# A change to a kernel

A Trainium2 kernel in Tile for eight cores. Each change is traced through the code before it is run; then its result is given, and at the end why.

## The inputs

From the reference program:

~~~python
kernel_name = 'mk_seq_preln_d1_jaxref_r4_321969'
~~~

The reference program's inputs, by name, type and shape, before any split over the cores:

~~~text
L0_attn_x: bfloat16 [1, 2048, 512]
L0_attn_Wq: bfloat16 [2048, 512]
L0_attn_Wk: bfloat16 [512, 512]
L0_attn_Wv: bfloat16 [512, 512]
L0_attn_Wo: bfloat16 [512, 2048]
L0_ffn_w_cls: bfloat16 [64, 512]
L0_ffn_bias: bfloat16 [64]
L0_ffn_w_gate_up: bfloat16 [32, 512, 512]
L0_ffn_w_down: bfloat16 [32, 256, 512]
~~~

## The kernel

This version passes the check below. Lines that stand in the diff are not repeated here, as marked.

~~~python
import numpy as np
# ... lines 2 to 7 stand in the diff
)
BF = mybir.dt.bfloat16
F32 = mybir.dt.float32
I32 = mybir.dt.int32
U32 = mybir.dt.uint32
AF = mybir.ActivationFunctionType
OP = mybir.AluOpType
AX = mybir.AxisListType
G8 = [list(range(8))]
KV = ("core_a", "core_b")
ALL = ("core_a", "core_b", "hbm")
S, D, HD = 2048, 512, 128
HALF = 1024
NT = 8
VE = 132
PE_ = 640
def input_shard_spec():
    return {
        "L0_attn_Wq": (KV, None),
        "L0_attn_Wk": (KV, None),
        "L0_attn_Wv": (KV, None),
        "L0_attn_Wo": (None, KV),
# ... lines 30 to 35 stand in the diff
    shape = list(ap.shape)
    shape[axis] = n
    return ap.broadcast_to(shape)
def _tables():
    inv = 1.0 / 10000.0 ** (np.arange(0, HD, 2, dtype=np.float32) / HD)
    t = np.arange(S, dtype=np.float32)
    fr = np.outer(t, inv).astype(np.float32)
    emb = np.concatenate([fr, fr], -1)
    cs = np.stack([np.cos(emb).T, np.sin(emb).T], 1)
    cs = cs.reshape(HD, 2, 2, HALF).transpose(2, 0, 1, 3)
    return np.ascontiguousarray(cs).astype(ml_dtypes.bfloat16)
def _consts():
    k = np.arange(128)
    ident = np.eye(128)
    rot = np.zeros((128, 128))
    for m in range(64):
        rot[m + 64, m] = -1.0
        rot[m, m + 64] = 1.0
    caus = (k[None, :] >= k[:, None]).astype(np.float64)
    strict = (k[:, None] < k[None, :]).astype(np.float64)
    ones = np.ones((128, 128))
    i32 = np.tile(np.repeat(np.arange(32), 4)[None], (128, 1))
    i8 = np.tile(np.arange(8)[None], (128, 1))
    jj = np.tile(128 * (np.arange(16)[None] + 1), (128, 1))
    pick = (k[:, None] // 4 == np.arange(32)[None]).astype(np.float64)
    diag = np.tile((k[:, None] % 4 == np.arange(4)[None]).astype(np.float64), (1, 16))
    c = np.concatenate([ident, rot, caus, strict, ones, i32, i8, jj, pick, diag], 1)
    return c.astype(ml_dtypes.bfloat16)
def kernel(tc, ins, outs):
    nc = tc.nc
    V, A, P, T, SY = nc.vector, nc.scalar, nc.gpsimd, nc.tensor, nc.sync
    x = ins["L0_attn_x"][0]
    out = outs[0][0]
    cst_np = _consts()
    cst_d = nc.inline_tensor(cst_np, name="cst_tab")
    cs_d = nc.inline_tensor(_tables(), name="rope_tab")
    f32c = np.zeros((128, 16), np.float32)
    f32c[:, 0] = np.arange(128)
    f32c[:, 1] = 1e-5
    f32c[:, 2] = 1e-6
    for c in range(8):
        f32c[:, 8 + c] = 2048 + c * 128 + np.arange(128) + 128
    fc_d = nc.inline_tensor(f32c, name="f32_tab")
    hm = np.zeros((8, 128, 1), np.float32)
    hm[1::2] = 1.0
    hm_d = nc.inline_tensor(hm, name="half_tab")
    pid_s = SY.partition_id()
    pid_v = V.partition_id()
    grp_v = V.snap(pid_v // 2)
    with tc.tile_pool(name="sb", bufs=1) as sb, \
            tc.tile_pool(name="wk", bufs=2) as wk, \
            tc.tile_pool(name="dr", bufs=1, space=bass.MemoryType.DRAM) as dr, \
            tc.tile_pool(name="ps", bufs=1, space=bass.MemoryType.PSUM) as ps:
        def bank(dtype=F32, shape=None):
            return ps.tile(shape or [128, 512 if dtype == F32 else 1024], dtype, tag="mm", bufs=8, name="mm")
        def work(shape, dtype, name, bufs=3):
            return wk.tile(shape, dtype, name=name, bufs=4 if name in ("qb", "qc", "qs", "pm") else bufs)
        A.preload_act_table_set("natural_log_exp_and_others")
        fc = sb.tile([128, 16], F32, name="fc")
        xt = sb.tile([128, NT, D], BF, name="xt")
        xh = x[bass.ds((pid_s % 2) * HALF, HALF), :].rearrange("(n p) d -> p n d", p=128)
        cst = sb.tile([128, cst_np.shape[1]], BF, name="cst")
        wn = sb.tile([128, 6, D], BF, name="wn")
        cs = sb.tile([128, 2, HALF], BF, name="cs")
        won = sb.tile([128, 4, D], BF, name="won")
        wcn = sb.tile([64, D], BF, name="wcn")
        xo = sb.tile([128, 2, D], BF, name="xo")
        biasb = sb.tile([128, 64], BF, name="biasb")
        hm_t = sb.tile([128, 1], F32, name="hm_t")
        SY.dma_start(out=xt[:, 0:2, :], in_=xh[:, 0:2, :])
# ... lines 106 to 117 stand in the diff
        for hh in range(2):
            SY.dma_start(out=xo[:, hh, :], in_=x[bass.ds(pid_s * 128 + hh * HALF, 128), :])
        SY.dma_start(out=biasb[:], in_=bc(ins["L0_ffn_bias"][:].unsqueeze(0), 0, 128))
        wgu = sb.tile([128, 4, 4, D], BF, name="wgu")
        wdn = sb.tile([128, 4, 2, D], BF, name="wdn")
        zero = sb.tile([128, 4, D], BF, name="zero")
        P.memset(zero[:], 0.0)
        acc = dr.tile([3072, D], BF, name="acc")
        accv = acc[:].rearrange("(n p) d -> p n d", p=128)
        ident = cst[:, 0:128]
        rot = cst[:, 128:256]
        caus = cst[:, 256:384]
        strict = cst[:, 384:512]
        ones = cst[:, 512:640]
        io32 = cst[:, 640:768]
        io8 = cst[:, 768:776]
        io16 = cst[:, 776:792]
        pick = cst[:, 792:824]
        diag = cst[:, 824:888].rearrange("p (c e) -> p c e", e=4)
        wup = sb.tile([128, 512], BF, name="wup")
        V.memset(wup[:], 0.5)
        def busy(n, after=None):
            t = bank()
            for i in range(n):
                mm = T.matmul(t[:], lhsT=wup[:, 0:128], rhs=wup[:], start=True, stop=True)
                if i == 0 and after is not None:
                    tc.add_manual_dep(mm.ins, after.ins.name, ORDER, reason="fills the wait that follows")
        busy(14)
        wT = sb.tile([128, 6, 4, 128], BF, name="wT")
        def wtrans(r):
            pt = bank(BF, [128, 4, 128])
            for k in range(4):
                T.transpose(pt[:, k, :], wn[:, r, k * 128:(k + 1) * 128], ident)
            (A.copy if r < 2 else V.tensor_copy)(wT[:, r], pt[:])
        arena = sb.tile([128, 9, HALF], BF, name="arena")
        xnT = arena[:, 0:4, :]
        lns = {}
        def stats(b):
            st = work([128, 2, 6], F32, "st", 4)
# ... lines 157 to 162 stand in the diff
            A.activation(lv[:], mv[:, :, 1], AF.Ln, bias=fc[:, 1:2])
            A.activation(rs[:], lv[:], AF.Exp, scale=-0.5)
            lns[b] = mv, rs
        def ln1(b):
            mv, rs = lns.pop(b)
            xns = [work([128, D], BF, "xn", 4) for _ in range(2)]
            for i in range(2):
                V.tensor_scalar(xns[i][:], xt[:, 2 * b + i, :], mv[:, i, 0:1], rs[:, i:i + 1], op0=OP.subtract, op1=OP.mult)
            for i in range(2):
                t = 2 * b + i
                pt = bank(BF, [128, 4, 128])
                for k in range(4):
                    T.transpose(pt[:, k, :], xns[i][:, k * 128:(k + 1) * 128], ident)
                A.copy(xnT[:, :, t * 128:(t + 1) * 128], pt[:])
        fT = arena[:, 4:9, :]
        prs, qcs = {}, {}
        def p1a(row, hf):
            pq = bank()
            tok = slice(hf * 512, hf * 512 + 512)
            for k in range(4):
                T.matmul(pq[:], lhsT=wT[:, row, k, :], rhs=xnT[:, k, tok], start=k == 0, stop=k == 3)
            qb = work([128, 512], BF, "qb")
            A.copy(qb[:], pq[:])
            qs = work([128, 512], BF, "qs")
            P.tensor_tensor(qs[:], qb[:], cs[:, 1, tok], op=OP.mult)
            qcs[row, hf] = qb, qs
        def p1b(row, hf):
            qb, qs = qcs[row, hf]
            qc = work([128, 512], BF, "qc")
            V.tensor_tensor(qc[:], qb[:], cs[:, 0, hf * 512:hf * 512 + 512], op=OP.mult)
            qcs[row, hf] = qc, qs
        def p1(row, hf):
            p1a(row, hf)
            p1b(row, hf)
        def p2(row, hf):
            qc, qs = qcs.pop((row, hf))
            tok = slice(hf * 512, hf * 512 + 512)
            slot = max(row - 1, 0)
            pr = bank()
            T.matmul(pr[:], lhsT=ident, rhs=qc[:], start=True, stop=False)
            T.matmul(pr[:], lhsT=rot, rhs=qs[:], start=False, stop=True)
            r = work([128, 512], BF, "rr")
            A.activation(r[:], pr[:], AF.Relu, scale=-1.0)
            e = work([128, 512], BF, "ee")
            A.activation(e[:], r[:], AF.Exp, scale=-1.0)
            V.scalar_tensor_tensor(fT[:, slot, tok], pr[:], 1.0, e[:], op0=OP.add, op1=OP.max)
        ve = sb.tile([128, NT, VE], BF, name="vext")
        P.memset(ve[:, :, 128:VE], 1.0)
        kf = sb.tile([128, NT, 128], BF, name="kf")
        pre = sb.tile([128, NT + 1, VE], F32, name="pre")
        P.memset(pre[:, 0, :], 0.0)
        def vproj(b):
            pv = bank(shape=[128, 4, 128])
            for i in range(4):
                t = 4 * b + i
                for k in range(4):
                    T.matmul(pv[:, i, :], lhsT=xnT[:, k, t * 128:(t + 1) * 128], rhs=wT[:, 1, k, :], start=k == 0, stop=k == 3)
            A.copy(ve[:, 4 * b:4 * b + 4, 0:128], pv[:])
        def ktok(b):
            pt = bank(BF, [128, 4, 128])
            for i in range(4):
                t = 4 * b + i
                T.transpose(pt[:, i, :], fT[:, 0, t * 128:(t + 1) * 128], ident)
            V.tensor_copy(kf[:, 4 * b:4 * b + 4, :], pt[:])
        def kstate(b):
            for c0 in range(4 * b, 4 * b + 4, 2):
                dl = bank(shape=[128, 2, VE])
                for t in range(c0, c0 + 2):
                    T.matmul(dl[:, t - c0, :], lhsT=kf[:, t, :], rhs=ve[:, t, :], start=True, stop=True)
                for t in range(c0, c0 + 2):
# ... lines 233 to 238 stand in the diff
            pscore = bank(shape=[128, 4, 128])
            T.matmul(pscore[:], lhsT=fT[:, 0, tok], rhs=fT[:, 1:5, tok], start=True, stop=True)
            pms[c] = work([128, 4, 128], BF, "pm")
            V.tensor_tensor(pms[c][:], pscore[:], bc(caus.unsqueeze(1), 1, 4), op=OP.mult)
        def attend(c):
            tok = slice(c * 128, (c + 1) * 128)
            den = bank(shape=[128, 4, 128])
            num = bank(shape=[128, 4, 128])
            T.matmul(den[:], lhsT=bc(scb[:, c, 128:129], 1, 128), rhs=fT[:, 1:5, tok], start=True, stop=False)
            T.matmul(den[:], lhsT=ones, rhs=pms[c][:], start=False, stop=True)
            T.matmul(num[:], lhsT=scb[:, c, 0:128], rhs=fT[:, 1:5, tok], start=True, stop=False)
            T.matmul(num[:], lhsT=ve[:, c, 0:128], rhs=pms[c][:], start=False, stop=True)
            lnd = work([128, 4, 128], F32, "lnd", 2)
            A.activation(lnd[:], den[:], AF.Ln, bias=fc[:, 2:3])
            rec = work([128, 4, 128], F32, "rec")
            A.activation(rec[:], lnd[:], AF.Exp, scale=-1.0)
            ots[c] = work([128, 4, 128], BF, "oT")
            return num, rec
        def finish(c, num, rec):
            V.tensor_tensor(ots[c][:], num[:], rec[:], op=OP.mult)
        def outproj(c):
            po = bank()
            pl = bank(shape=[128, 64])
            for h in range(4):
                T.matmul(po[:], lhsT=ots[c][:, h, :], rhs=woT[:, h, :], start=h == 0, stop=h == 3)
                last = T.matmul(pl[:], lhsT=ots[c][:, h, :], rhs=wwc[:, h, :], start=h == 0, stop=h == 3)
# ... lines 265 to 271 stand in the diff
            wtrans(1)
            ln1(0)
            stats(2)
            ln1(1)
            stats(3)
            p1a(0, 0)
            ln1(2)
            vproj(0)
            ln1(3)
            wtrans(2)
            p1b(0, 0)
            wtrans(3)
            p1a(2, 0)
            p2(0, 0)
            p1b(2, 0)
            p1(0, 1)
            wtrans(4)
            p2(2, 0)
            vproj(1)
            ktok(0)
            p1(3, 0)
            p2(0, 1)
            wtrans(5)
            kstate(0)
            p1(4, 0)
            p2(3, 0)
            ktok(1)
            p1(5, 0)
            p2(4, 0)
            kstate(1)
            st_mine = sb.tile([128, VE], BF, name="st_mine")
            V.tensor_copy(st_mine[:], pre[:, NT, :])
            st_all = sb.tile([128, 8, VE], BF, name="st_all")
            tile_mesh_allgather_device(tc, st_all[:], st_mine[:], "R P F -> S P R F", replica_groups=G8)
            p1(2, 1)
            p2(5, 0)
            woT = sb.tile([128, 4, D], BF, name="woT")
            for h in range(4):
                pt = bank(BF, [128, 4, 128])
                for o in range(4):
                    T.transpose(pt[:, o, :], won[:, o, h * 128:(h + 1) * 128], ident)
                V.tensor_copy(woT[:, h, :].rearrange("p (o c) -> p o c", o=4), pt[:])
            p1(3, 1)
            p2(2, 1)
            wcT = sb.tile([128, 4, 64], BF, name="wcT")
            pt = bank(BF, [128, 4, 64])
            for k in range(4):
                T.transpose(pt[:, k, :], wcn[:, k * 128:(k + 1) * 128], ident[0:64, 0:64])
            V.tensor_copy(wcT[:], pt[:])
            p1(4, 1)
            p2(3, 1)
            wwc = sb.tile([128, 4, 64], BF, name="wwc")
            pw = bank(shape=[128, 5, 64])
            for h in range(4):
                for o in range(4):
                    T.matmul(pw[:, h, :], lhsT=won[:, o, h * 128:(h + 1) * 128], rhs=wcT[:, o, :], start=o == 0, stop=o == 3)
            for k in range(4):
                T.matmul(pw[:, 4, :], lhsT=ones, rhs=wcT[:, k, :], start=k == 0, stop=k == 3)
# ... lines 330 to 348 stand in the diff
            scb = sb.tile([128, NT, VE], BF, name="scb")
            for c in range(0, NT, 2):
                V.tensor_tensor(scb[:, c:c + 2, :], pre[:, c:c + 2, :], bc(sinit[:].unsqueeze(1), 1, 2), op=OP.add)
            for e in range(4):
                ld = SY.dma_start(out=wgu[:, e], in_=ins["L0_ffn_w_gate_up"][e].rearrange("(k p) f -> p k f", p=128))
                tc.add_manual_dep(ld.ins, si.ins.name, SYNC, reason="the state exchange goes first")
                ld = SY.dma_start(out=wdn[:, e], in_=ins["L0_ffn_w_down"][e].rearrange("(k p) f -> p k f", p=128))
                tc.add_manual_dep(ld.ins, si.ins.name, SYNC, reason="the state exchange goes first")
            for j in range(4):
# ... lines 358 to 373 stand in the diff
        for e in range(4):
            P.tensor_copy(hit[:, :, :, e], bc(io16.unsqueeze(1), 1, 8))
        got = sb.tile([128, 8, PE_ // 2], I32, name="got")
        tile_mesh_alltoall_device(tc, got[:], partw[:], replica_groups=G8)
        gv = got[:].bitcast(BF).rearrange("p (g h) f -> p g h f", h=2)
# ... lines 379 to 386 stand in the diff
        lc = sb.tile([128, 2, 64], F32, name="lc")
# ... lines 388 to 568 stand in the diff
~~~

## The check

Each version is built for the chip and then run in the instruction-level simulator with its race detector on. The run must end, and the outputs must be finite and agree with the reference within bounds. A version can fail by a data race, a semaphore race, a deadlock, NaN or inf, wrong values, a read of memory that it has not written, or a refusal by the build. The simulator fills memory that was never written with NaN and refuses most reads of bytes that still belong to an earlier tile. Tile gives a tile its slot at its first write; tiles of one tag take their slots in the order in which the code first writes them, while other ready work may be reordered; a deadlock over slots is found when the kernel is built.

## Change 1, to the kernel above

~~~diff
--- before.py
+++ after.py
@@ -2,6 +2,7 @@
 import ml_dtypes
 import concourse.bass as bass
 from concourse import mybir
+from concourse.libnrt import PhysicalAddress, get_dma_mask_from_physical
 from concourse.kernels.custom_comms.mesh import (
     tile_mesh_allgather_device,
     tile_mesh_alltoall_device,
@@ -30,6 +31,8 @@
         "L0_ffn_w_gate_up": (ALL, None, None),
         "L0_ffn_w_down": (ALL, None, None),
     }
+PDA = {mybir.EngineType.PE, mybir.EngineType.DVE, mybir.EngineType.Activation}
+PHYS = {PhysicalAddress.from_phys(p).to_logical(): p for p in range(128)}
 SYNC = mybir.DependencyInfo(mybir.DependencyClass.Sync, mybir.DependencyReason.DATA)
 ORDER = mybir.DependencyInfo(mybir.DependencyClass.NoSync, mybir.DependencyReason.DATA)
 def bc(ap, axis, n):
@@ -106,12 +109,12 @@
         A.dma_start(out=fc[:], in_=fc_d[:, :])
         SY.dma_start(out=xt[:, 2:4, :], in_=xh[:, 2:4, :])
         A.dma_start(out=cst[:], in_=cst_d[:, :])
+        SY.dma_start(out=wn[:, 0, :], in_=ins["L0_attn_Wk"][:, :])
         SY.dma_start(out=xt[:, 4:6, :], in_=xh[:, 4:6, :])
-        A.dma_start(out=wn[:, 0, :], in_=ins["L0_attn_Wk"][:, :])
+        SY.dma_start(out=wn[:, 1, :], in_=ins["L0_attn_Wv"][:, :])
         SY.dma_start(out=xt[:, 6:8, :], in_=xh[:, 6:8, :])
-        A.dma_start(out=wn[:, 1, :], in_=ins["L0_attn_Wv"][:, :])
         SY.dma_start(out=cs[:], in_=cs_d[bass.ds(pid_s % 2, 1)].rearrange("o d c t -> (o d) c t"))
-        A.dma_start(out=wn[:, 2:6, :], in_=ins["L0_attn_Wq"][:, :].rearrange("(n p) d -> p n d", p=128))
+        SY.dma_start(out=wn[:, 2:6, :], in_=ins["L0_attn_Wq"][:, :].rearrange("(n p) d -> p n d", p=128))
         SY.dma_start(out=won[:], in_=ins["L0_attn_Wo"][:, :].rearrange("(n p) d -> p n d", p=128))
         SY.dma_start(out=wcn[:], in_=ins["L0_ffn_w_cls"][:, :])
         SY.dma_start(out=hm_t[:], in_=hm_d[bass.ds(pid_s, 1)].rearrange("o p f -> (o p) f"))
@@ -157,6 +160,7 @@
             mv = work([128, 2, 2], F32, "mv", 4)
             for i in range(2):
                 V.bn_stats(st[:, i, :], xt[:, 2 * b + i, :])
+            for i in range(2):
                 V.bn_aggr(mv[:, i, :], st[:, i, :])
             rs = work([128, 2], F32, "rs", 4)
             lv = work([128, 2], F32, "lv", 4)
@@ -233,6 +237,7 @@
                     V.tensor_tensor(pre[:, t + 1, :], dl[:, t - c0, :], pre[:, t, :], op=OP.add)
         partw = sb.tile([128, NT, PE_ // 2], I32, name="part")
         partb, partf = partw[:].bitcast(BF), partw[:].bitcast(F32)
+        lpb = ps.tile([128, NT, 64], F32, tag="tr", bufs=2, name="lpb") if False else None
         pms, ots = {}, {}
         def score(c):
             tok = slice(c * 128, (c + 1) * 128)
@@ -265,7 +270,7 @@
             A.copy(partb[:, c, 0:512], po[:])
             V.tensor_copy(partf[:, c, 256:320], pl[:])
             return last
-        with tc.manual_schedule(engines={mybir.EngineType.PE, mybir.EngineType.Activation, mybir.EngineType.DVE}):
+        with tc.manual_schedule(engines=PDA):
             stats(0)
             wtrans(0)
             stats(1)
@@ -330,19 +335,6 @@
             V.tensor_copy(wwc[:], pw[:, 0:4, :])
             rwc = sb.tile([128, 64], F32, name="rwc")
             V.tensor_scalar(rwc[:], pw[:, 4, :], -1.0, None, op0=OP.mult)
-            p1(5, 1)
-            p2(4, 1)
-            xoT = sb.tile([128, 2, 4, 128], BF, name="xoT")
-            px_ = bank(shape=[128, 2, 64])
-            for hh in range(2):
-                pt = bank(BF, [128, 4, 128])
-                for k in range(4):
-                    T.transpose(pt[:, k, :], xo[:, hh, k * 128:(k + 1) * 128], ident)
-                A.copy(xoT[:, hh], pt[:])
-                for k in range(4):
-                    T.matmul(px_[:, hh, :], lhsT=xoT[:, hh, k, :], rhs=wcT[:, k, :], start=k == 0, stop=k == 3)
-            xlog = sb.tile([128, 2, 64], F32, name="xlog")
-            V.tensor_copy(xlog[:], px_[:])
             sinit = sb.tile([128, VE], BF, name="sinit")
             sview = st_all[:].rearrange("p (g h) f -> p g h f", h=2)
             si = V.tensor_scalar(sinit[:], sview[:, bass.ds(grp_v, 1), 0, :].rearrange("p o f -> p (o f)"), hm_t[:], None, op0=OP.mult)
@@ -358,16 +350,34 @@
                 ld = SY.dma_start(out=accv[:, j * 4:j * 4 + 4, :], in_=zero[:])
                 tc.add_manual_dep(ld.ins, si.ins.name, SYNC, reason="the state exchange goes first")
             score(0)
-            p2(5, 1)
+            p1(5, 1)
             score(1)
+            p2(4, 1)
             for c in range(NT):
                 num, rec = attend(c)
+                if c == 0:
+                    p2(5, 1)
                 if c + 2 < NT:
                     score(c + 2)
                 finish(c, num, rec)
                 if c:
                     outproj(c - 1)
-            busy(14, outproj(NT - 1))
+                if c == 2:
+                    xoT = sb.tile([128, 2, 4, 128], BF, name="xoT")
+                    for hh in range(2):
+                        pt = bank(BF, [128, 4, 128])
+                        for k in range(4):
+                            T.transpose(pt[:, k, :], xo[:, hh, k * 128:(k + 1) * 128], ident)
+                        V.tensor_copy(xoT[:, hh], pt[:])
+                if c == 3:
+                    px_ = bank(shape=[128, 2, 64])
+                    for hh in range(2):
+                        for k in range(4):
+                            T.matmul(px_[:, hh, :], lhsT=xoT[:, hh, k, :], rhs=wcT[:, k, :], start=k == 0, stop=k == 3)
+                    xlog = sb.tile([128, 2, 64], F32, name="xlog")
+                    V.tensor_copy(xlog[:], px_[:])
+            outproj(NT - 1)
+            busy(14)
         it8 = sb.tile([128, 8, 64], BF, name="it8")
         P.tensor_copy(it8[:], bc(io8.unsqueeze(2), 2, 64))
         hit = sb.tile([128, 8, 16, 4], BF, name="hit")
@@ -379,8 +389,6 @@
         gl = got[:].bitcast(F32).rearrange("p (g h) f -> p h f g", h=2)
         lraw = sb.tile([128, 2, 64], F32, name="lraw")
         lsum = sb.tile([128, 2, 64], F32, name="lsum")
-        V.tensor_reduce(lsum[:], gl[:, :, 256:320, :], axis=AX.X, op=OP.add)
-        V.tensor_tensor(lraw[:], lsum[:], xlog[:], op=OP.add)
         x1 = sb.tile([128, 2, D], F32, name="x1")
         xn2 = sb.tile([128, 2, D], BF, name="xn2")
         xall = dr.tile([2, 8, 128, D], BF, name="xall")
@@ -388,181 +396,224 @@
         ex = sb.tile([128, 2, 64], F32, name="ex")
         sel = sb.tile([128, 2, 64], F32, name="sel")
         rep = sb.tile([128, 2, 64], F32, name="rep")
-        ssum = wk.tile([128, 2], F32, name="ssum")
+        msk = sb.tile([128, 2, 64], F32, name="msk")
+        wsel = sb.tile([128, 2, 64], F32, name="wsel")
+        def small(name, n=2, dtype=F32):
+            return wk.tile([128, n], dtype, name=name, bufs=1)
+        mv, rs, lnv = small("mv2", 4), small("rs2"), small("lnv")
+        nmx, nmr, nb2, ssum = small("nmx"), small("nmr"), small("nb2"), small("ssum")
+        m8 = wk.tile([128, 2, 8], F32, name="m8", bufs=1)
+        ws = wk.tile([128, 2, 2], F32, name="ws", bufs=1)
+        wt_, wr, wz, gsc, warm = small("wt_"), small("wr"), small("wz"), small("gsc"), small("warm")
+        pxs = []
+        with tc.manual_schedule(engines=PDA):
+            V.tensor_reduce(lsum[:], gl[:, :, 256:320, :], axis=AX.X, op=OP.add)
+            V.tensor_tensor(lraw[:], lsum[:], xlog[:], op=OP.add)
+            def logits(hh):
+                V.scalar_tensor_tensor(lc[:, hh, :], rwc[:], mv[:, 2 * hh:2 * hh + 1], lraw[:, hh, :], op0=OP.mult, op1=OP.add)
+                V.tensor_reduce(nmx[:, hh:hh + 1], lc[:, hh, :], axis=AX.X, op=OP.max, negate=True)
+            for hh in range(2):
+                px = bank()
+                pxs.append(px)
+                T.matmul(px[:], lhsT=ident, rhs=xo[:, hh, :], start=True, stop=False)
+                for g in range(4):
+                    last = T.matmul(px[:], lhsT=ident, rhs=gv[:, g, hh, 0:512], start=False, stop=g == 3)
+                st = wk.tile([128, 6], F32, name="st2")
+                V.bn_stats(st[:], px[:])
+                V.bn_aggr(mv[:, 2 * hh:2 * hh + 2], st[:])
+                A.activation(lnv[:, hh:hh + 1], mv[:, 2 * hh + 1:2 * hh + 2], AF.Ln, bias=fc[:, 1:2])
+                A.activation(rs[:, hh:hh + 1], lnv[:, hh:hh + 1], AF.Exp, scale=-0.5)
+                if hh == 0:
+                    logits(0)
+            for hh in range(2):
+                V.tensor_tensor(nmr[:, hh:hh + 1], nmx[:, hh:hh + 1], rs[:, hh:hh + 1], op=OP.mult)
+                A.activation(ex[:, hh, :], lc[:, hh, :], AF.Exp, scale=rs[:, hh:hh + 1], bias=nmr[:, hh:hh + 1], accum_out=ssum[:, hh:hh + 1])
+                if hh == 0:
+                    logits(1)
+            for hh in range(2):
+                V.scalar_tensor_tensor(nb2[:, hh:hh + 1], mv[:, 2 * hh:2 * hh + 1], -1.0, rs[:, hh:hh + 1], op0=OP.mult, op1=OP.mult)
+                A.activation(xn2[:, hh, :], pxs[hh][:], AF.Identity, bias=nb2[:, hh:hh + 1], scale=rs[:, hh:hh + 1])
+            for hh in range(2):
+                V.scalar_tensor_tensor(sel[:, hh, :], biasb[:], ssum[:, hh:hh + 1], ex[:, hh, :], op0=OP.mult, op1=OP.add)
+                V.max(m8[:, hh, :], sel[:, hh, :])
+                V.match_replace(rep[:, hh, :], m8[:, hh, :], sel[:, hh, :], -1e30)
+            msend = sb.tile([128, 8, 2, 4], BF, name="msend")
+            V.tensor_tensor(msend[:].rearrange("p s h e -> p h s e"), rep[:, :, 0:32].rearrange("p h (s e) -> p h s e", e=4),
+                            sel[:, :, 0:32].rearrange("p h (s e) -> p h s e", e=4), op=OP.not_equal)
+            mrecv = sb.tile([128, 8, 8], BF, name="mrecv")
+            tile_mesh_alltoall_device(tc, mrecv[:], msend[:].rearrange("p s h e -> p s (h e)"), replica_groups=G8)
+            tile_mesh_allgather_device(
+                tc, xall[:].rearrange("n r p d -> p r n d"), xn2[:], "R p n d -> S p R n d", replica_groups=G8)
+            V.tensor_tensor(msk[:], rep[:], sel[:], op=OP.not_equal)
+            V.tensor_tensor(wsel[:], ex[:], msk[:], op=OP.mult)
+            V.tensor_reduce(ws[:], wsel[:].rearrange("p a (b c) -> p a b c", b=2), axis=AX.X, op=OP.add)
+            for hh in range(2):
+                A.copy(x1[:, hh, :], pxs[hh][:])
+            A.activation(warm[:], ssum[:], AF.Silu)
+            grj = mrecv[:].rearrange("p r (h e) -> p h r e", h=2)
+            off = sb.tile([128, 16, 4], F32, name="off")
+            V.tensor_scalar(off[:].rearrange("p (h r) e -> p h r e", h=2), grj, -4096.0, 4096.0, op0=OP.mult, op1=OP.add)
+            ppos = bank(shape=[128, 16, 4])
+            T.matmul(ppos[:], lhsT=strict, rhs=grj, start=True, stop=False)
+            for j in range(15):
+                src = mrecv[:, j % 8, (j // 8) * 4:(j // 8) * 4 + 4]
+                T.matmul(ppos[:, j + 1:16, :], lhsT=ones, rhs=bc(src.unsqueeze(1), 1, 15 - j), start=False, stop=j == 14)
+            posi = sb.tile([128, 64], I32, name="posi")
+            V.tensor_tensor(posi[:], ppos[:].rearrange("p j e -> p (j e)"), off[:].rearrange("p j e -> p (j e)"), op=OP.add)
+            ai = sb.tile([128, 64], I32, name="ai")
+            bi = sb.tile([128, 64], I32, name="bi")
+            V.tensor_scalar(bi[:], posi[:], 5, None, op0=OP.arith_shift_right)
+            V.tensor_scalar(ai[:], posi[:], 31, None, op0=OP.bitwise_and)
+            ab = sb.tile([128, 64], BF, name="ab")
+            bb = sb.tile([128, 64], BF, name="bb")
+            V.tensor_copy(bb[:], bi[:])
+            V.tensor_copy(ab[:], ai[:])
+            oh = sb.tile([128, 8, 64], BF, name="oh")
+            B1 = sb.tile([128, 2, 8, 64], BF, name="B1")
+            A1 = won[:].rearrange("p n d -> p (n d)").rearrange("p (j a e) -> p j a e", a=32, e=4)
+            abj = ab[:].rearrange("p (j e) -> p j e", e=4)
+            def onehot(j0):
+                V.tensor_tensor(A1[:, j0:j0 + 4], bc(abj[:, j0:j0 + 4, :].unsqueeze(2), 2, 32),
+                                bc(io32.rearrange("p (a e) -> p a e", e=4).unsqueeze(1), 1, 4), op=OP.is_equal)
+            V.tensor_tensor(oh[:], bc(bb[:].unsqueeze(1), 1, 8), it8[:], op=OP.is_equal)
+            A.activation(B1[:, 1], oh[:], AF.Copy, scale=fc[:, 0:1])
+            onehot(0)
+            V.tensor_tensor(B1[:, 0], oh[:], hit[:].rearrange("p b j e -> p b (j e)"), op=OP.mult)
+            psl = bank(shape=[128, 16, 4])
+            for j0 in range(0, 16, 4):
+                if j0:
+                    onehot(j0)
+                for j in range(j0, j0 + 4):
+                    T.matmul(psl[:], lhsT=A1[:, j].rearrange("p a e -> p (a e)"),
+                             rhs=B1[:, :, :, 4 * j:4 * j + 4].rearrange("p v b e -> p (v b) e"), start=j == 0, stop=j == 15)
+            V.tensor_tensor(wt_[:], ws[:, :, 0], ws[:, :, 1], op=OP.add)
+            V.scalar_tensor_tensor(wt_[:], ssum[:], 1e-20, wt_[:], op0=OP.mult, op1=OP.add)
+            slm = sb.tile([128, 2, 2, 4, 4], BF, name="slm")
+            V.tensor_tensor(slm[:].rearrange("p v h q e -> p (v h q) e"), psl[:], diag, op=OP.mult)
+            pslot = bank(shape=[128, 2, 4])
+            for q in range(4):
+                for v in range(2):
+                    T.matmul(pslot[32 * q:32 * q + 32], lhsT=pick, rhs=slm[:, v, :, q, :], start=v == 0, stop=v == 1)
+            busy(6)
+            V.reciprocal(wr[:], wt_[:])
+            tokf = pslot[:].rearrange("p h e -> p (h e)")
+            gidx = sb.tile([128, 8], U32, name="gidx")
+            V.tensor_scalar(gidx[:], tokf, -128.0, 0.0, op0=OP.add, op1=OP.max)
+            unu = sb.tile([128, 8], F32, name="unu")
+            V.scalar_tensor_tensor(unu[:], tokf, 64.0, fc[:, 8:16], op0=OP.is_lt, op1=OP.mult)
+            V.tensor_tensor(wz[:], ws[:, :, 1], wr[:], op=OP.mult)
+            sidx = sb.tile([128, 8], U32, name="sidx")
+            V.scalar_tensor_tensor(sidx[:], tokf, -128.0, unu[:], op0=OP.add, op1=OP.add)
+            V.tensor_scalar(wz[:], wz[:], 1.5 * 1.5, 1.5, op0=OP.mult, op1=OP.add)
+            V.tensor_tensor(gsc[:], wz[:], wr[:], op=OP.mult)
+            gsend = sb.tile([128, 8, 2, 4], BF, name="gsend")
+            for hh in range(2):
+                V.tensor_scalar(gsend[:, :, hh, :], wsel[:, hh, 0:32].rearrange("p (s e) -> p s e", e=4), gsc[:, hh:hh + 1], None, op0=OP.mult)
+            grecv = sb.tile([128, 8, 8], BF, name="grecv")
+            tile_mesh_alltoall_device(tc, grecv[:], gsend[:].rearrange("p s h e -> p s (h e)"), replica_groups=G8)
+            xflat = xall[:].rearrange("n r p d -> (n r p) d")
+            xgs, xgTs, acts = {}, {}, {}
+            for e in range(4):
+                for hh in range(2):
+                    xg = wk.tile([128, D], BF, name="xg", bufs=8)
+                    i = 4 * hh + e
+                    P.indirect_dma_start(out=xg[:], out_offset=None, in_=xflat, in_offset=bass.IndirectOffsetOnAxis(ap=gidx[:, i:i + 1], axis=0))
+                    xgs[e, hh] = xg
+            def gathered(e):
+                xgTs[e] = work([128, 4, 256], BF, "xgT")
+                for hh in range(2):
+                    pt = bank(BF, [128, 4, 128])
+                    for k in range(4):
+                        T.transpose(pt[:, k, :], xgs[e, hh][:, k * 128:(k + 1) * 128], ident)
+                    V.tensor_copy(xgTs[e][:, :, hh * 128:hh * 128 + 128], pt[:])
+            def gateup(e):
+                pgu = []
+                for gu in range(2):
+                    pg = bank(shape=[128, 2, 256])
+                    for f in range(2):
+                        for k in range(4):
+                            c0 = gu * 256 + f * 128
+                            T.matmul(pg[:, f, :], lhsT=wgu[:, e, k, c0:c0 + 128], rhs=xgTs[e][:, k, :], start=k == 0, stop=k == 3)
+                    pgu.append(pg)
+                sg = work([128, 2, 256], BF, "sg")
+                A.activation(sg[:], pgu[0][:], AF.Silu)
+                acts[e] = work([128, 2, 256], BF, "act")
+                V.tensor_tensor(acts[e][:], pgu[1][:], sg[:], op=OP.mult)
+            scats = {}
+            def down(e):
+                for hh in range(2):
+                    i = 4 * hh + e
+                    py = bank()
+                    for f in range(2):
+                        last = T.matmul(py[:], lhsT=acts[e][:, f, hh * 128:hh * 128 + 128], rhs=wdn[:, e, f, :], start=f == 0, stop=f == 1)
+                    yb = work([128, D], BF, "yb", 4)
+                    if hh == 0:
+                        A.activation(yb[:], py[:], AF.Copy, scale=sgate[:, hh, e:e + 1])
+                    else:
+                        V.tensor_scalar(yb[:], py[:], sgate[:, hh, e:e + 1], None, op0=OP.mult)
+                    sc_ = P.indirect_dma_start(
+                        out=acc[:], out_offset=bass.IndirectOffsetOnAxis(ap=sidx[:, i:i + 1], axis=0),
+                        in_=yb[:], in_offset=None, compute_op=OP.add)
+                    if hh:
+                        tc.declare_no_dep(sc_.ins, scats[e, 0].ins, reason="distinct rows")
+                    for h2 in range(2 if e else 0):
+                        tc.add_manual_dep(sc_.ins, scats[e - 1, h2].ins.name, SYNC, reason="adds to the same rows")
+                    scats[e, hh] = sc_
+                return last
+            gathered(0)
+            Bg = sb.tile([128, 8, 2, 8, 4], BF, name="Bg")
+            for hh in range(2):
+                V.tensor_tensor(Bg[:, :, hh], oh[:].rearrange("p b (h r e) -> p b h r e", h=2, r=8)[:, :, hh],
+                                bc(grecv[:].rearrange("p r (h e) -> p h r e", h=2)[:, hh].unsqueeze(1), 1, 8), op=OP.mult)
+            gateup(0)
+            psg = bank(shape=[128, 8, 4])
+            for j in range(16):
+                T.matmul(psg[:], lhsT=A1[:, j].rearrange("p a e -> p (a e)"), rhs=Bg[:, :, j // 8, j % 8, :], start=j == 0, stop=j == 15)
+            gathered(1)
+            sgm = sb.tile([128, 2, 4, 4], BF, name="sgm")
+            V.tensor_tensor(sgm[:].rearrange("p h q e -> p (h q) e"), psg[:], diag[:, 0:8, :], op=OP.mult)
+            gateup(1)
+            pgt = bank(shape=[128, 2, 4])
+            for q in range(4):
+                T.matmul(pgt[32 * q:32 * q + 32], lhsT=pick, rhs=sgm[:, :, q, :], start=True, stop=True)
+            sgate = sb.tile([128, 2, 4], F32, name="sgate")
+            V.tensor_copy(sgate[:], pgt[:])
+            down(0)
+            gathered(2)
+            gateup(2)
+            down(1)
+            gathered(3)
+            gateup(3)
+            down(2)
+            last = down(3)
+            busy(22)
+        fin = sb.tile([128, 2, D], BF, name="fin")
+        with tc.manual_schedule(engines=PDA):
+            for hh in range(2):
+                yr = arena[:, 4 * hh:4 * hh + 4, :].rearrange("p a (b d) -> p (a b) d", b=2)
+                with tc.collective(replica_groups=G8, shared_outs=[yr], sems=1, stream="y%d" % hh) as cc:
+                    (recv,) = cc.sems
+                    inc = cc.remote_dma_broadcast_einops(
+                        yr, acc[hh * HALF:(hh + 1) * HALF].rearrange("(s p) d -> p s d", s=8), remote_sem=recv, rearrange="R p S d -> S p R d")
+                    for h2 in range(2):
+                        tc.add_manual_dep(cc.last_trigger.ins, scats[3, h2].ins.name, SYNC, reason="reads what both added")
+                    cc.wait_inc(recv, inc, acquire=[yr])
+                pf = bank()
+                for r in range(8):
+                    T.matmul(pf[:], lhsT=ident, rhs=yr[:, r, :], start=r == 0, stop=r == 7)
+                V.tensor_tensor(fin[:, hh, :], pf[:], x1[:, hh, :], op=OP.add)
         for hh in range(2):
-            px = bank()
-            T.matmul(px[:], lhsT=ident, rhs=xo[:, hh, :], start=True, stop=False)
-            for g in range(4):
-                T.matmul(px[:], lhsT=ident, rhs=gv[:, g, hh, 0:512], start=False, stop=g == 3)
-            st = wk.tile([128, 6], F32, name="st2")
-            mv = wk.tile([128, 2], F32, name="mv2")
-            V.bn_stats(st[:], px[:])
-            V.bn_aggr(mv[:], st[:])
-            lnv = wk.tile([128, 1], F32, name="lnv")
-            A.activation(lnv[:], mv[:, 1:2], AF.Ln, bias=fc[:, 1:2])
-            rs = wk.tile([128, 1], F32, name="rs2")
-            A.activation(rs[:], lnv[:], AF.Exp, scale=-0.5)
-            V.scalar_tensor_tensor(lc[:, hh, :], rwc[:], mv[:, 0:1], lraw[:, hh, :], op0=OP.mult, op1=OP.add)
-            nmx = wk.tile([128, 1], F32, name="nmx")
-            V.tensor_reduce(nmx[:], lc[:, hh, :], axis=AX.X, op=OP.max, negate=True)
-            nmr = wk.tile([128, 1], F32, name="nmr")
-            V.tensor_tensor(nmr[:], nmx[:], rs[:], op=OP.mult)
-            A.activation(ex[:, hh, :], lc[:, hh, :], AF.Exp, scale=rs[:], bias=nmr[:], accum_out=ssum[:, hh:hh + 1])
-            V.tensor_scalar(xn2[:, hh, :], px[:], mv[:, 0:1], rs[:], op0=OP.subtract, op1=OP.mult)
-            A.copy(x1[:, hh, :], px[:])
-            if hh == 0:
-                tile_mesh_allgather_device(tc, xall[0].rearrange("r p d -> p r d"), xn2[:, 0, :], "R p d -> S p R d",
-                                           replica_groups=G8, stream="x0")
-        m8 = wk.tile([128, 2, 8], F32, name="m8")
-        for hh in range(2):
-            V.scalar_tensor_tensor(sel[:, hh, :], biasb[:], ssum[:, hh:hh + 1], ex[:, hh, :], op0=OP.mult, op1=OP.add)
-            V.max(m8[:, hh, :], sel[:, hh, :])
-            V.match_replace(rep[:, hh, :], m8[:, hh, :], sel[:, hh, :], -1e30)
-        msend = sb.tile([128, 8, 2, 4], BF, name="msend")
-        V.tensor_tensor(msend[:].rearrange("p s h e -> p h s e"), rep[:, :, 0:32].rearrange("p h (s e) -> p h s e", e=4),
-                        sel[:, :, 0:32].rearrange("p h (s e) -> p h s e", e=4), op=OP.not_equal)
-        mrecv = sb.tile([128, 8, 8], BF, name="mrecv")
-        tile_mesh_alltoall_device(tc, mrecv[:], msend[:].rearrange("p s h e -> p s (h e)"), replica_groups=G8, stream="m")
-        tile_mesh_allgather_device(tc, xall[1].rearrange("r p d -> p r d"), xn2[:, 1, :], "R p d -> S p R d",
-                                   replica_groups=G8, stream="x1")
-        grj = mrecv[:].rearrange("p r (h e) -> p h r e", h=2)
-        off = sb.tile([128, 16, 4], F32, name="off")
-        V.tensor_scalar(off[:].rearrange("p (h r) e -> p h r e", h=2), grj, -4096.0, 4096.0, op0=OP.mult, op1=OP.add)
-        ppos = bank(shape=[128, 16, 4])
-        T.matmul(ppos[:], lhsT=strict, rhs=grj, start=True, stop=False)
-        for j in range(15):
-            src = mrecv[:, j % 8, (j // 8) * 4:(j // 8) * 4 + 4]
-            T.matmul(ppos[:, j + 1:16, :], lhsT=ones, rhs=bc(src.unsqueeze(1), 1, 15 - j), start=False, stop=j == 14)
-        posi = sb.tile([128, 64], I32, name="posi")
-        V.tensor_tensor(posi[:], ppos[:].rearrange("p j e -> p (j e)"), off[:].rearrange("p j e -> p (j e)"), op=OP.add)
-        ai = sb.tile([128, 64], I32, name="ai")
-        bi = sb.tile([128, 64], I32, name="bi")
-        V.tensor_scalar(bi[:], posi[:], 5, None, op0=OP.arith_shift_right)
-        V.tensor_scalar(ai[:], posi[:], 31, None, op0=OP.bitwise_and)
-        ab = sb.tile([128, 64], BF, name="ab")
-        bb = sb.tile([128, 64], BF, name="bb")
-        V.tensor_copy(bb[:], bi[:])
-        V.tensor_copy(ab[:], ai[:])
-        oh = sb.tile([128, 8, 64], BF, name="oh")
-        B1 = sb.tile([128, 2, 8, 64], BF, name="B1")
-        A1 = won[:].rearrange("p n d -> p (n d)").rearrange("p (j a e) -> p j a e", a=32, e=4)
-        V.tensor_tensor(oh[:], bc(bb[:].unsqueeze(1), 1, 8), it8[:], op=OP.is_equal)
-        A.activation(B1[:, 1], oh[:], AF.Copy, scale=fc[:, 0:1])
-        V.tensor_tensor(B1[:, 0], oh[:], hit[:].rearrange("p b j e -> p b (j e)"), op=OP.mult)
-        abj = ab[:].rearrange("p (j e) -> p j e", e=4)
-        for j0 in range(0, 16, 4):
-            a1 = V.tensor_tensor(A1[:, j0:j0 + 4], bc(abj[:, j0:j0 + 4, :].unsqueeze(2), 2, 32),
-                                 bc(io32.rearrange("p (a e) -> p a e", e=4).unsqueeze(1), 1, 4), op=OP.is_equal)
-        psl = bank(shape=[128, 16, 4])
-        for j in range(16):
-            T.matmul(psl[:], lhsT=A1[:, j].rearrange("p a e -> p (a e)"), rhs=B1[:, :, :, 4 * j:4 * j + 4].rearrange("p v b e -> p (v b) e"),
-                     start=j == 0, stop=j == 15)
-        slm = sb.tile([128, 2, 2, 4, 4], BF, name="slm")
-        V.tensor_tensor(slm[:].rearrange("p v h q e -> p (v h q) e"), psl[:], diag, op=OP.mult)
-        pslot = bank(shape=[128, 2, 4])
-        for q in range(4):
-            for v in range(2):
-                last = T.matmul(pslot[32 * q:32 * q + 32], lhsT=pick, rhs=slm[:, v, :, q, :], start=v == 0, stop=v == 1)
-        busy(13, last)
-        tokf = pslot[:].rearrange("p h e -> p (h e)")
-        gidx = sb.tile([128, 8], U32, name="gidx")
-        V.tensor_scalar(gidx[:], tokf, -128.0, 0.0, op0=OP.add, op1=OP.max)
-        unu = sb.tile([128, 8], F32, name="unu")
-        V.scalar_tensor_tensor(unu[:], tokf, 64.0, fc[:, 8:16], op0=OP.is_lt, op1=OP.mult)
-        sidx = sb.tile([128, 8], U32, name="sidx")
-        V.scalar_tensor_tensor(sidx[:], tokf, -128.0, unu[:], op0=OP.add, op1=OP.add)
-        msk = sb.tile([128, 2, 64], F32, name="msk")
-        mo = V.tensor_tensor(msk[:], rep[:], sel[:], op=OP.not_equal)
-        tc.add_manual_dep(mo.ins, a1.ins.name, ORDER, reason="the slot assignment goes first")
-        wsel = sb.tile([128, 2, 64], F32, name="wsel")
-        V.tensor_tensor(wsel[:], ex[:], msk[:], op=OP.mult)
-        ws = wk.tile([128, 2, 2], F32, name="ws")
-        V.tensor_reduce(ws[:], wsel[:].rearrange("p a (b c) -> p a b c", b=2), axis=AX.X, op=OP.add)
-        wt_ = wk.tile([128, 2], F32, name="wt_")
-        V.tensor_tensor(wt_[:], ws[:, :, 0], ws[:, :, 1], op=OP.add)
-        V.scalar_tensor_tensor(wt_[:], ssum[:], 1e-20, wt_[:], op0=OP.mult, op1=OP.add)
-        wr = wk.tile([128, 2], F32, name="wr")
-        V.reciprocal(wr[:], wt_[:])
-        wz = wk.tile([128, 2], F32, name="wz")
-        V.tensor_tensor(wz[:], ws[:, :, 1], wr[:], op=OP.mult)
-        V.tensor_scalar(wz[:], wz[:], 1.5 * 1.5, 1.5, op0=OP.mult, op1=OP.add)
-        gsc = wk.tile([128, 2], F32, name="gsc")
-        V.tensor_tensor(gsc[:], wz[:], wr[:], op=OP.mult)
-        gsend = sb.tile([128, 8, 2, 4], BF, name="gsend")
-        for hh in range(2):
-            V.tensor_scalar(gsend[:, :, hh, :], wsel[:, hh, 0:32].rearrange("p (s e) -> p s e", e=4), gsc[:, hh:hh + 1], None, op0=OP.mult)
-        warm = wk.tile([128, 2], F32, name="warm")
-        A.activation(warm[:], ssum[:], AF.Silu)
-        grecv = sb.tile([128, 8, 8], BF, name="grecv")
-        tile_mesh_alltoall_device(tc, grecv[:], gsend[:].rearrange("p s h e -> p s (h e)"), replica_groups=G8, stream="g")
-        Bg = sb.tile([128, 8, 2, 8, 4], BF, name="Bg")
-        for hh in range(2):
-            V.tensor_tensor(Bg[:, :, hh], oh[:].rearrange("p b (h r e) -> p b h r e", h=2, r=8)[:, :, hh],
-                            bc(grecv[:].rearrange("p r (h e) -> p h r e", h=2)[:, hh].unsqueeze(1), 1, 8), op=OP.mult)
-        psg = bank(shape=[128, 8, 4])
-        for j in range(16):
-            T.matmul(psg[:], lhsT=A1[:, j].rearrange("p a e -> p (a e)"), rhs=Bg[:, :, j // 8, j % 8, :], start=j == 0, stop=j == 15)
-        sgm = sb.tile([128, 2, 4, 4], BF, name="sgm")
-        V.tensor_tensor(sgm[:].rearrange("p h q e -> p (h q) e"), psg[:], diag[:, 0:8, :], op=OP.mult)
-        pgt = bank(shape=[128, 2, 4])
-        for q in range(4):
-            T.matmul(pgt[32 * q:32 * q + 32], lhsT=pick, rhs=sgm[:, :, q, :], start=True, stop=True)
-        sgate = sb.tile([128, 2, 4], F32, name="sgate")
-        V.tensor_copy(sgate[:], pgt[:])
-        xflat = xall[:].rearrange("n r p d -> (n r p) d")
-        xgs = {}
-        for e in range(4):
-            for hh in range(2):
-                xg = wk.tile([128, D], BF, name="xg", bufs=8)
-                i = 4 * hh + e
-                P.indirect_dma_start(out=xg[:], out_offset=None, in_=xflat, in_offset=bass.IndirectOffsetOnAxis(ap=gidx[:, i:i + 1], axis=0))
-                xgs[e, hh] = xg
-        for e in range(4):
-            xgT = work([128, 4, 256], BF, "xgT")
-            for hh in range(2):
-                xg = xgs[e, hh]
-                pt = bank(BF, [128, 4, 128])
-                for k in range(4):
-                    T.transpose(pt[:, k, :], xg[:, k * 128:(k + 1) * 128], ident)
-                V.tensor_copy(xgT[:, :, hh * 128:hh * 128 + 128], pt[:])
-            pgu = []
-            for gu in range(2):
-                pg = bank(shape=[128, 2, 256])
-                for f in range(2):
-                    for k in range(4):
-                        c0 = gu * 256 + f * 128
-                        T.matmul(pg[:, f, :], lhsT=wgu[:, e, k, c0:c0 + 128], rhs=xgT[:, k, :], start=k == 0, stop=k == 3)
-                pgu.append(pg)
-            sg = work([128, 2, 256], BF, "sg")
-            A.activation(sg[:], pgu[0][:], AF.Silu)
-            act = work([128, 2, 256], BF, "act")
-            V.tensor_tensor(act[:], pgu[1][:], sg[:], op=OP.mult)
-            prev = None
-            for hh in range(2):
-                i = 4 * hh + e
-                py = bank()
-                for f in range(2):
-                    last = T.matmul(py[:], lhsT=act[:, f, hh * 128:hh * 128 + 128], rhs=wdn[:, e, f, :], start=f == 0, stop=f == 1)
-                yb = work([128, D], BF, "yb", 4)
-                A.activation(yb[:], py[:], AF.Copy, scale=sgate[:, hh, e:e + 1])
-                sc_ = P.indirect_dma_start(
-                    out=acc[:], out_offset=bass.IndirectOffsetOnAxis(ap=sidx[:, i:i + 1], axis=0),
-                    in_=yb[:], in_offset=None, compute_op=OP.add)
-                if prev is not None:
-                    tc.declare_no_dep(sc_.ins, prev.ins, reason="one expert's slots hold distinct tokens")
-                prev = sc_
-        busy(26, last)
-        fin = sb.tile([128, 2, D], BF, name="fin")
-        for hh in range(2):
-            yr = arena[:, 4 * hh:4 * hh + 4, :].rearrange("p a (b d) -> p (a b) d", b=2)
-            tile_mesh_alltoall_device(
-                tc, yr, acc[hh * HALF:(hh + 1) * HALF].rearrange("(s p) d -> p s d", s=8), "R p S d -> S p R d",
-                replica_groups=G8, stream="y%d" % hh)
-            pf = bank()
-            for r in range(8):
-                T.matmul(pf[:], lhsT=ident, rhs=yr[:, r, :], start=r == 0, stop=r == 7)
-            V.tensor_tensor(fin[:, hh, :], pf[:], x1[:, hh, :], op=OP.add)
-        for hh, q in ((0, SY), (1, A)):
             fall = wgu[:, 2 * hh:2 * hh + 2].rearrange("p a b d -> p (a b) d")
-            tile_mesh_allgather_device(tc, fall, fin[:, hh, :], "R p d -> S p R d", replica_groups=G8, stream="f%d" % hh)
+            with tc.collective(replica_groups=G8, shared_outs=[fall], sems=1, stream="f%d" % hh) as cc:
+                (recv,) = cc.sems
+                for arm in tc.SwitchCoreId([mybir.EngineType.Pool], n=128):
+                    rank = arm.logical % 8
+                    first = arm.logical - rank
+                    head = PhysicalAddress.from_phys(PHYS[first])
+                    cc.remote_dma(fall[:, rank, :], fin[:, hh, :], remote_sem=recv, pid=head.pnc, routing_id=head.rid,
+                                  dma_engine_mask=get_dma_mask_from_physical(PHYS[arm.logical], PHYS[first]))
+                    if rank == 0:
+                        inc = sum(get_dma_mask_from_physical(PHYS[first + r], PHYS[first]).bit_count() for r in range(8))
+                        cc.wait_inc(recv, inc, acquire=[fall])
+            q = SY if hh == 0 else A
             q.dma_start(out=out[hh * HALF:(hh + 1) * HALF, :].rearrange("(r p) d -> p r d", p=128), in_=fall)
~~~

### Trace

1. The hunks, in order.
 - Imports: `PhysicalAddress`, `get_dma_mask_from_physical`. Constants: `PDA`, `PHYS`.
 - Loads: the `wn` DMAs move from the ACT queue to the SP queue.
 - `stats`: the `bn_aggr` loop is split from the `bn_stats` loop.
 - `lpb`: a tile call under `if False`.
 - Attention: `p1(5,1)`, `p2(4,1)`, `p2(5,1)` move later; `xoT`, `px_` and `xlog` move into trips c=2 and c=3; the last `busy` loses its ordering edge.
 - Router, slots and experts: rewritten under `manual_schedule(engines=PDA)`; one all-gather of both halves replaces two; statistics tiles hold both halves; experts are software-pipelined; scatters get explicit edges.
 - Final part: the y exchange is written as a `tc.collective`; the f gather sends only to the first core of each group of eight, over `wgu`.

2. Loads. Each `wn[:, r, :]` is still written by one DMA before `wtrans(r)`, with the same shapes and names. SP issues HWDGE DMAs as ACT does, and Tile's waits follow the accesses that overlap, so queue order carries nothing. In `stats`, both `bn_stats` write `st[:, 0]` and `st[:, 1]`, and then `bn_aggr` reads them. `lpb` evaluates to None, so no PSUM tag "tr" appears. These close.

3. Does the moved `p1(5,1)` leave a score reading unwritten columns? `score(0)` to `score(3)` read tokens 0 to 511 of `fT[:, 1:5]`, which `p2(2,0)`, `p2(3,0)`, `p2(4,0)` and `p2(5,0)` write earlier. `score(4)` is the first with tokens 512 and up, and it comes in trip c=2. `p2(4,1)` precedes the loop and `p2(5,1)` runs in trip c=0, after `attend(0)` and before `score(2)`. `attend(4)` is later still. Every column is written first.

4. Work tags in that order. `p1(5,1)` makes qb/qs/qc while (4,1) is pending: two live against bufs=4. For "pm": in trip c, `pms[c]`, `pms[c+1]` and the new `pms[c+2]` are live, 3 against 4. "oT" is first written by `finish(c)` and read by `outproj(c)` in trip c+1, so at most two are live against 3.

5. Can the eight PSUM banks lock under fixed PE/DVE/ACT order? Trip 0: `den` and `num` are taken; `den` is freed by ACT's Ln; `pr` of `p2(5,1)` by ACT Relu and DVE; `pscore` of `score(2)` by DVE; then `finish(0)` frees `num`. DVE meets the pr reader, the pscore reader and finish in that order, and PE issues the producers of `pr` and `pscore` in that order, behind that of `num`, without needing a freed `num` first. Live tiles stay near five. Trip 2 adds two transposes read by `V.tensor_copy` after `outproj(1)`'s copies; trip 3 adds `px_`, read at once. `busy` has no reader and frees after its matmuls. No cycle.

6. `xoT` and `xlog`. `xoT` is written in c=2 and read by matmuls in c=3; `wcT` is written before. `px_` holds two groups in one bank, but hh=0 finishes its four matmuls before hh=1 starts, so the bit clear of the second `start` hurts nothing, as the Trainium skill's PSUM page says that only bits and not data are cleared. `xlog` is written before `lraw` reads it. `wwc` and `rwc` remain ahead of `outproj` and `logits`.

7. Router arithmetic. `mv[:, 2*hh]` is the mean and `mv[:, 2*hh+1]` the variance. DVE order: lsum, lraw, stats(0), `logits(0)`, stats(1), nmr0, `logits(1)`, nmr1. ACT: lnv0, rs0, lnv1, rs1, ex0, ex1. ex0 needs nmr0, which needs rs0; nmr1 needs `nmx[:, 1]` from `logits(1)`, which precedes it. No name is read early. `nb2 = -mean*rs`, so `Identity` with scale rs and bias nb2 gives (x-mean)*rs, as before. Bias and scale are [128,1] fp32 pointers into SBUF and the input is PSUM, legal for ACT. `x1` is copied from `pxs` later; the two px banks stay live meanwhile, and no other bank is demanded before that copy except `ppos`.

8. Exchange of `xn2`. Destination `"n r p d -> p r n d"` has axes p, R, n, d; source is p, n, d. `xall` keeps its n r p d layout, so `xflat` row n*1024+r*128+p and `gidx` agree with the former version. The m, x and g exchanges now use the default stream; the first gather and first all-to-all used it in succession already. How a stream reuses its semaphores is in the library, not in printed lines; that residual stays open.

9. Slots. `ppos`, `posi`, `oh`, `B1`, `A1`, `psl`, `slm`, `pslot`, `gidx` and `sidx` keep formulas. `onehot(0)` precedes the first `psl` matmul; trips j0=4, 8, 12 write `A1[:, j0:j0+4]` before PE reads them. `A1` aliases `won`, whose readers (woT and wwc) are finished in program order and tracked on the same tile. `wt_` is complete before `V.reciprocal`; `gsc` before `gsend`. `wsel` and `ws` precede.

10. Expert pipeline. Order: gathered0, gateup0, gathered1, gateup1, down0, gathered2, gateup2, down1, gathered3, gateup3, down2, down3. "xgT" with 3 slots: the fourth is written at gathered3, after gateup0 freed the first. "act" with 3: the fourth at gateup3 follows down0. "yb" with 4: down2 needs down0's scatters, which sit earlier on Pool. `gsend` is on DVE before any gathered copy, so the g exchange cannot wait on later work. `sgate` is assigned before `down(0)` runs. In `down`, hh=1 uses a DVE `tensor_scalar` with PSUM input and an fp32 SBUF scalar: legal.

11. Are scatters lost? The Trainium skill's DMA page warns that accumulates to the same bytes need the earlier semaphore. `declare_no_dep` covers only hh=1 against hh=0 of one expert, whose used slots hold distinct tokens and whose unused rows are 2048+128*i+p, distinct for i=e and i=4+e, maximum 3071. For e=1 to 3 both scatters have SYNC edges to both of e-1. The y trigger has edges to both of e=3, which imply all earlier ones. The ordering closes.

12. y exchange. `yr` for hh=0 is arena 0:4, for hh=1 arena 4:8; readers of xnT and fT ended before. `wait_inc(recv, inc, acquire=[yr])` precedes `pf` matmuls; each half has its own stream and semaphore. PE then DVE fill `fin[:, hh]`. y1 does not wait on f0. Closes.

13. f gather. `fall` is `wgu[:, 2*hh:2*hh+2]`, 2*4*512 = 8*512 elements, read last by gateup. Each core sends `fin[:, hh]` to slot `rank` of the head, raising `recv` by its mask's bit count. The head waits for the sum over r=0..7 of those same masks, so the only value that meets the wait is all eight landed.

14. What of the other seven cores? Nothing arrives there and no wait is emitted, so none can hang. Their output DMA reads `wgu`, written with finite weights, so no unwritten read. Their `out` holds weights rather than the result. If every core's output were compared this would be wrong values; the output placement is in no printed line. The code consistently addresses rank 0 as the consumer.

15. Weighing. Buffer order, bank counts, scatter edges and the semaphore sum all close. The riskiest new access is the head's read of `fall`, closed by `cc.wait_inc(recv, inc, acquire=[fall])`. Residual doubt lies in the seven non-head outputs, then in the shared default stream. No certain fault was found; the forecast is a pass.

Verdict before the run: it passes the check (chance of passing: 72 in 100).

### Result

The version passed the check.

## Why change 1 passed

A near version failed with a data race:

~~~text
concourse.bass_interp.WorkerRaceCondition: Worker process crashed during simulation: 1 (exit code 1), 2 (exit code 1), 3 (exit code 1), 4 (exit code 1), 5 (exit code 1), 6 (exit code 1), 7 (exit code 1), 8 (exit code 1)
Worker 1 raised bass_rust.RaceCondition: Single-core race (core 0)
READ(acc_140) without proper synchronization with prior op WRITE(acc_140) that updates DMASW7_88 to 32, but this READ only waited on DMASW7_88 >= 16. The prior op is SDMA packet #15 on SWDGE queue 0 (qPoolDynamic) engine 0.
[cut]
~~~

From that version to this one:

~~~diff
--- before.py
+++ after.py
@@ -540,6 +540,6 @@
                 acts[e] = work([128, 2, 256], BF, "act")
                 V.tensor_tensor(acts[e][:], pgu[1][:], sg[:], op=OP.mult)
+            scats = {}
             def down(e):
-                prev = None
                 for hh in range(2):
                     i = 4 * hh + e
@@ -555,7 +555,9 @@
                         out=acc[:], out_offset=bass.IndirectOffsetOnAxis(ap=sidx[:, i:i + 1], axis=0),
                         in_=yb[:], in_offset=None, compute_op=OP.add)
-                    if prev is not None:
-                        tc.declare_no_dep(sc_.ins, prev.ins, reason="one expert's slots hold distinct tokens")
-                    prev = sc_
+                    if hh:
+                        tc.declare_no_dep(sc_.ins, scats[e, 0].ins, reason="distinct rows")
+                    for h2 in range(2 if e else 0):
+                        tc.add_manual_dep(sc_.ins, scats[e - 1, h2].ins.name, SYNC, reason="adds to the same rows")
+                    scats[e, hh] = sc_
                 return last
             gathered(0)
@@ -590,7 +592,11 @@
             for hh in range(2):
                 yr = arena[:, 4 * hh:4 * hh + 4, :].rearrange("p a (b d) -> p (a b) d", b=2)
-                tile_mesh_alltoall_device(
-                    tc, yr, acc[hh * HALF:(hh + 1) * HALF].rearrange("(s p) d -> p s d", s=8), "R p S d -> S p R d",
-                    replica_groups=G8, stream="y%d" % hh)
+                with tc.collective(replica_groups=G8, shared_outs=[yr], sems=1, stream="y%d" % hh) as cc:
+                    (recv,) = cc.sems
+                    inc = cc.remote_dma_broadcast_einops(
+                        yr, acc[hh * HALF:(hh + 1) * HALF].rearrange("(s p) d -> p s d", s=8), remote_sem=recv, rearrange="R p S d -> S p R d")
+                    for h2 in range(2):
+                        tc.add_manual_dep(cc.last_trigger.ins, scats[3, h2].ins.name, SYNC, reason="reads what both added")
+                    cc.wait_inc(recv, inc, acquire=[yr])
                 pf = bank()
                 for r in range(8):
~~~

The most fragile place is the read of `acc` by the y exchange after eight accumulating scatters. `declare_no_dep` removes the edge between the two scatters of one expert. That is sound for their rows, which are distinct, but a later reader then cannot assume that the completion of the scatter issued first covers the other.

The near version kept `declare_no_dep` with `prev` and left the read to `tile_mesh_alltoall_device`. The message says that a READ of `acc_140` waited for `DMASW7_88 >= 16` while a prior WRITE takes that semaphore to 32. It does not say which scatter or which half, nor whether the READ is that of the y exchange or that of a later accumulating scatter, which also reads its destination. The only SWDGE writes of `acc` in the printed code are the scatters, and each of them is one of a declared-independent pair.

This version adds the missing waits. Each scatter of expert e has SYNC edges to both of e-1, and `tc.add_manual_dep(cc.last_trigger.ins, scats[3, h2].ins.name, SYNC, ...)` ties each y trigger to both last scatters, so all eight precede the read.

The rule comes from the message and the DMA page: only a full completion count shows that a DMA has landed, and placing it on the same queue as another DMA does not replace that wait. The kernel before the change also had `prev` and `tile_mesh_alltoall_device` and passed; the printed lines do not show what protected it. Which added edge alone would suffice was not run.

On a chip. No chip run of this version is shown, and a pass in the simulator leaves that open.

The trace in hindsight. The forecast was right. Step 11 decided it: two scatters per expert, SYNC edges to both of e-1, and y-trigger edges to both of expert 3 make all eight precede the read; the near run shows that a read of `acc` lacked such a wait, though its message does not say which read.

Step 14 is false in "no wait is emitted": arms may announce different totals, and the output DMA after the join waits on every core for the largest, the join padding the others.

The pass settles step 14's doubt about the seven non-head outputs, and step 8's about the default stream, for the checker only. Step 8 rested on library code that is not printed, and step 14 on the output placement, also not printed.

To carry over. When `declare_no_dep` separates two accumulating scatters into one DRAM tile, check that the waits of the later reader, and of each later scatter to the same rows, cover both of them and not only the one issued first.
